# A change to a kernel

A Trainium2 kernel in raw Bass. Each change is traced through the code before it is run; then its result is given, and at the end why.

## The inputs

From the reference program:

~~~python
kernel_name = 'mk_early_fusion_embed_d2_tok_img1024_r4_9e9d65'
~~~

The reference program's inputs, by name, type and shape:

~~~text
x: float32 [32, 3, 128, 128]
x_txt: int32 [32, 128]
L0_tok_W: float32 [768, 256]
L0_tok_b: float32 [256]
L0_txt_weight: float32 [50257, 256]
L0_attn_wq: float32 [256, 256]
L0_attn_wk: float32 [256, 256]
L0_attn_wv: float32 [256, 256]
L0_ffn_w_up: float32 [1024, 256]
L0_ffn_w_down: float32 [256, 1024]
L1_attn_omega: float32 [1, 1, 512]
L1_attn_Win: float32 [1024, 256]
L1_attn_Wl: float32 [512, 512]
L1_attn_bl: float32 [512]
L1_attn_Wv: float32 [512, 512]
L1_attn_bv: float32 [512]
L1_attn_Wout: float32 [256, 512]
L1_ffn_router_indices: int32 [512, 2]
L1_ffn_routing_weights: float32 [512, 8]
L1_ffn_gate_up_proj: float32 [8, 256, 512]
L1_ffn_gate_up_proj_bias: float32 [8, 512]
L1_ffn_down_proj: float32 [8, 256, 256]
L1_ffn_down_proj_bias: float32 [8, 256]
~~~

## The kernel

This version passes the check below. Parts that the changes do not touch are left out, as marked.

~~~python
from contextlib import ExitStack
import concourse.bass as bass
from concourse import mybir
ALU = mybir.AluOpType
ACT = mybir.ActivationFunctionType
F32 = mybir.dt.float32
F32R = mybir.dt.float32r
I32 = mybir.dt.int32
U32 = mybir.dt.uint32
AX_X = mybir.AxisListType.X
P = 128
NB = 32
D = 256
DC = D // P
N_IMG = 64
N_TXT = 128
T = N_IMG + N_TXT
KP = 3 * 16 * 16
KPC = KP // P
FF = 1024
FC = FF // P
G = NB // 2
TILES = 3
GT = TILES * P
DI = 512
# ... lines 26 to 31 left out
MT = 512
LIMIT = 7.0
ALPHA = 1.702
def wait(eng, sem, count):
    if isinstance(count, int) and count <= 0:
        return
    eng.wait_ge(sem, count)
def settle(eng):
    eng.nop(nofuse=True)
# ... lines 41 to 43 left out
def part_a(nc, W, io, consts):
    with ExitStack() as ctx:
# ... lines 46 to 49 left out
        stage = sb("weight_stage", [P, 4 * DI])
        absum, abparts = sb("abs_sum", [P, 4]), sb("abs_sum_parts", [P, 32])
        half_alpha = sb("half_alpha", [P, 2])
        bias_tok = sb("patch_bias", [P, D])
        ids = sb("text_ids", [P, 2, 2], I32)
        tok_h, tok_l = sb("tokW_hi", [P, KPC, D], F32R), sb("tokW_lo", [P, KPC, D], F32R)
        qk_h, qk_l = sb("qk_hi", [P, DC, D], F32R), sb("qk_lo", [P, DC, D], F32R)
# ... lines 57 to 60 left out
        patches = sb("patches", [P, KPC, P])
        pat_h, pat_l = sb("patches_hi", [P, KPC, P], F32R), sb("patches_lo", [P, KPC, P], F32R)
        emb = sb("embedded", [P, 2, TILES, D])
# ... lines 64 to 67 left out
        tT_h, tT_l = sb("tT_hi", [P, DC, GT], F32R), sb("tT_lo", [P, DC, GT], F32R)
# ... lines 69 to 76 left out
        den2, scale2 = sb("ln2_den", [P, TILES]), sb("ln2_scale", [P, TILES])
        xn2 = sb("x2_normed", [P, TILES, D])
        x2_h, x2_l = sb("x2T_hi", [P, DC, GT], F32R), sb("x2T_lo", [P, DC, GT], F32R)
        act = sb("gelu_out", [P, DEEP, GT])
        sq = sb("gelu_sq", [P, DEEP, GT])
        warm, warm_gelu = sb("exp_table_warm", [P, 1]), sb("gelu_table_warm", [P, 1])
# ... lines 83 to 85 left out
        wq, wk = (flat_act[:, i * DC * D:(i + 1) * DC * D].rearrange("p (a b) -> p a b", a=DC) for i in range(2))
        tern_tmp = sq[:].rearrange("p a b -> p (a b)")[:, 0:1024]
        vec, soft = sb("channel_vectors", [P, 3, IC]), sb("softplus", [P, 7, IC])
        ms, rms = sb("rms_mean", [P, TILES]), sb("rms_root", [P, TILES])
        rden, rscale = sb("rms_den", [P, TILES]), sb("rms_scale", [P, TILES])
        ps = ctx.enter_context(nc.psum_tensor("psA", [P, 8, 512], F32))
# ... lines 92 to 100 stand in the diff
                pT_lo pv_done rinv_done h1_done ln2_stats ln2_aggr ln2_pair ln2_roots ln2_den ln2_scale ln2_out
                x2T_done x2_hi x2_lo up_done gelu_done sq_done ffn_hi ffn_lo ffn_lo_v sqsum_done ss_done ms_done rms_done
                warmed gelu_warmed rden_done rscale_done down_done h2_done stored
                vec_in c1 c2 c3 c4 c5 c6 c7 c8 rows_out raw_in""".split():
# ... lines 105 to 107 left out
        chunks = []
        for src, hi, lo in ((io["tokW"], tok_h, tok_l), (io["wvT"], wv_h, wv_l)):
            cols = flat(hi).shape[1]
            for a in range(0, cols, 1024):
                b = min(cols, a + 1024)
# ... lines 113 to 126 stand in the diff
                if prepare is not None and isinstance(g, int):
                    prepare(g)
                for kind, k in order:
                    off = offset.get(kind, 1)
                    if not isinstance(g, int) or 0 <= g + off < G:
                        piece(kind, k, g + off, (sl + off) % 2, half + (sl + off) // 2)
            for g in (-4, -3, -2, -1, 0, 1):
                step(g, g % 2, g // 2)
            with eng.Fori(1, G // 2 - 2) as half_:
                step(2 * half_, 0, half_)
# ... lines 137 to 144 stand in the diff
        lo_pool = [k for k in range(FC) if k not in lo_vector]
        def wait_lo(eng, n, k):
            if k < 0:
                n, k = n - 1, k + FC
            if isinstance(n, int) and n < 0:
                return
            if k in lo_vector:
# ... lines 152 to 192 stand in the diff
                    sp.wait_ge(s["h2_done"], TILES * (n + 1))
                    for j in range(2):
                        sp.dma_start(io["h2"][2 * n + j, 0:N_IMG, :],
                                     h[j * N_IMG:(j + 1) * N_IMG, sl, 0, :]).then_inc(s["stored"], 16)
                        sp.dma_start(io["h2"][2 * n + j, N_IMG:T, :], h[:, sl, 1 + j, :]).then_inc(s["stored"], 16)
            run(sp, piece, prepare)
            sp.wait_ge(s["rows_out"], 16)
            sp.wait_ge(s["raw_in"], 64)
            sp.wait_ge(s["stored"], 64 * G)
        @block.gpsimd
        def _(pool):
            nc.gpsimd.memset(mask[:], 0.0).then_inc(s["mask_zero"], 1)
            pool.wait_ge(s["mask_zero"], 1)
            nc.gpsimd.affine_select(out=mask[:, 0, :], in_=mask[:, 0, :], compare_op=ALU.is_ge, fill=MASKED,
                                    base=0, pattern=[[-1, D]], channel_multiplier=1).then_inc(s["mask_zero"], 1)
            pool.wait_ge(s["mask_zero"], 2)
            nc.gpsimd.affine_select(out=mask[:, 0, 0:N_IMG], in_=mask[:, 0, 0:N_IMG], compare_op=ALU.is_ge,
                                    fill=MASKED, base=N_IMG - 1, pattern=[[0, N_IMG]],
                                    channel_multiplier=-1).then_inc(s["mask_zero"], 1)
            nc.gpsimd.memset(mask[:, 1, N_IMG:2 * N_IMG], MASKED)
            nc.gpsimd.memset(mask[:, 2, 0:N_IMG], MASKED)
# ... lines 214 to 229 stand in the diff
                                            ALU.subtract).then_inc(s["ffn_lo"], 1)
                if kind == "patch_split":
                    pool.wait_ge(s["patch_hi"], n + 1)
                    nc.gpsimd.tensor_tensor(pat_l[:], patches[:], pat_h[:].bitcast(F32),
                                            ALU.subtract).then_inc(s["patch_lo"], 1)
                if kind == "root1":
                    pool.wait_ge(s["ln_aggr"], n + 1)
                    settle(pool)
                    nc.gpsimd.tensor_scalar(ve[:], moments[:, :, 1], LN_EPS, None, ALU.add).then_inc(s["ln_ve"], 1)
# ... lines 239 to 241 left out
                if kind == "rscale":
# ... lines 243 to 245 left out
                if kind == "root2":
                    pool.wait_ge(s["ln2_aggr"], n + 1)
                    settle(pool)
                    nc.gpsimd.tensor_scalar(pair[:, 0, :], moments2[:, :, 1], 0.0, None, ALU.add)
                    nc.gpsimd.tensor_scalar(pair[:, 1, :], moments2[:, :, 1], LN_EPS, None,
                                            ALU.add).then_inc(s["ln2_pair"], 1)
# ... lines 252 to 274 stand in the diff
                nc.scalar.activation(out, in_, ACT.Copy).then_inc(done, 1)
            def square(n, k):
                j = FC * n + k
# ... lines 278 to 280 left out
                    out = sqsum[:]
                else:
                    wait(sc, s["sqsum_done"], (FC - 1) * n + k - DEEP)
# ... lines 284 to 289 stand in the diff
                    wait_lo(sc, n, k - DEEP)
                    wait(sc, s["sq_done"], j + 1 - DEEP)
                    nc.scalar.activation(act[:, k % DEEP, :], ps[:, 6 + k % 2, 0:GT], ACT.Gelu).then_inc(s["gelu_done"], 1)
# ... lines 293 to 296 left out
                if kind == "exp_table":
                    wait(sc, s["warmed"], n)
                    nc.scalar.activation(warm[:], ones[:, 0:1], ACT.Exp).then_inc(s["warmed"], 1)
                if kind == "gelu_table":
                    wait(sc, s["gelu_warmed"], n)
                    nc.scalar.activation(warm_gelu[:], ones[:, 0:1], ACT.Gelu).then_inc(s["gelu_warmed"], 1)
                if kind == "exp":
# ... lines 304 to 309 left out
                if kind == "pT_split":
                    hi(pT_h[:], ps[:, 0:2, :].rearrange("p a b -> p (a b)")[:, 0:5 * P]
                       .rearrange("p (a b) -> p a b", a=5), s["pT_hi"], s["pT_done"], s["pv_done"], n)
                if kind == "x_split":
                    hi(xT_h[:], XT[:, :, 0:GT], s["x_hi"], s["xT_done"], s["v_done"], n)
                if kind == "t_split":
                    hi(tT_h[:], ps[:, 2:4, 0:GT], s["t_hi"], s["t_done"], s["score_done"], n)
                if kind == "v_split":
                    hi(v_h[:], VO[:, 0:TILES * D].rearrange("p (a b) -> p a b", a=TILES), s["v_hi"], s["v_done"],
                       s["pv_done"], n)
                if kind == "x2_split":
                    sc.wait_ge(s["x2T_done"], n + 1)
                    wait(sc, s["up_done"], FC * n)
                    nc.scalar.activation(x2_h[:], XT[:, :, 0:GT], ACT.Copy).then_inc(s["x2_hi"], 1)
# ... lines 324 to 336 stand in the diff
                v.wait_ge(s["w_alpha"], n + 1)
                for part in range(2):
# ... lines 339 to 348 stand in the diff
            def softplus():
                omega = vec[:, 0, :]
                v.wait_ge(s["vec_in"], 16)
                nc.vector.scalar_tensor_tensor(out=soft[:, 0, :], in0=omega, scalar=-1.0, in1=omega, op0=ALU.mult,
                                               op1=ALU.max).then_inc(s["c1"], 1)
                v.wait_ge(s["c2"], 1)
                nc.vector.tensor_scalar(soft[:, 2, :], soft[:, 1, :], 1.0, None, ALU.add).then_inc(s["c3"], 1)
                v.wait_ge(s["c3"], 1)
                v.wait_ge(s["c4"], 1)
                nc.vector.tensor_scalar(soft[:, 4, :], soft[:, 2, :], -1.0, None, ALU.add).then_inc(s["c5"], 1)
                v.wait_ge(s["c5"], 1)
                nc.vector.tensor_scalar(soft[:, 5, :], soft[:, 4, :], 0.0, None, ALU.is_equal).then_inc(s["c5"], 1)
                v.wait_ge(s["c5"], 2)
                nc.vector.tensor_tensor(soft[:, 4, :], soft[:, 4, :], soft[:, 5, :], ALU.add).then_inc(s["c5"], 1)
                nc.vector.tensor_tensor(soft[:, 3, :], soft[:, 3, :], soft[:, 5, :], ALU.add).then_inc(s["c5"], 1)
                v.wait_ge(s["c5"], 4)
                nc.vector.reciprocal(soft[:, 6, :], soft[:, 4, :]).then_inc(s["c6"], 1)
                nc.vector.tensor_tensor(soft[:, 2, :], soft[:, 1, :], soft[:, 3, :], ALU.mult).then_inc(s["c6"], 1)
                v.wait_ge(s["c6"], 2)
                nc.vector.tensor_tensor(soft[:, 0, :], soft[:, 2, :], soft[:, 6, :], ALU.mult).then_inc(s["c7"], 1)
                v.wait_ge(s["c7"], 1)
                nc.vector.scalar_tensor_tensor(out=soft[:, 1, :], in0=omega, scalar=0.0, in1=soft[:, 0, :], op0=ALU.max,
                                               op1=ALU.add).then_inc(s["c7"], 1)
# ... lines 372 to 391 stand in the diff
            def piece(kind, k, n, sl, half):
                if kind == "gelu":
                    j = FC * n + k
# ... lines 395 to 398 left out
                    if k in lo_vector:
                        v.wait_ge(s["ffn_hi"], j + 1)
                        nc.vector.tensor_tensor(act_l[:, k, :], act[:, k % DEEP, :], act_h[:, k, :].bitcast(F32),
                                                ALU.subtract).then_inc(s["ffn_lo_v"], 1)
                if kind == "add":
# ... lines 404 to 406 left out
                    nc.vector.tensor_tensor(sqsum[:], sqsum[:], sq[:, k % DEEP, :], ALU.add).then_inc(s["sqsum_done"], 1)
                if kind == "x_split":
                    lo(xT_l[:], XT[:, :, 0:GT], xT_h[:].bitcast(F32), s["x_hi"], s["x_lo"], n)
                if kind == "t_split":
                    lo(tT_l[:], ps[:, 2:4, 0:GT], tT_h[:].bitcast(F32), s["t_hi"], s["t_lo"], n)
                if kind == "v_split":
                    lo(v_l[:], VO[:, 0:TILES * D].rearrange("p (a b) -> p a b", a=TILES), v_h[:].bitcast(F32),
                       s["v_hi"], s["v_lo"], n)
                if kind == "x2_split":
                    lo(x2_l[:], XT[:, :, 0:GT], x2_h[:].bitcast(F32), s["x2_hi"], s["x2_lo"], n)
                if kind == "pT_split":
# ... lines 418 to 429 stand in the diff
                    settle(v)
                    for i in range(TILES):
                        last = nc.vector.tensor_tensor_reduce(prob[:, i, :], SC[:, i * D:(i + 1) * D], mask[:, i, :],
                                                              1.0, MASKED, ALU.add, ALU.max, rowmax[:, i:i + 1])
                    last.then_inc(s["max_done"], 1)
                    v.wait_ge(s["max_done"], n + 1)
                    nc.vector.tensor_scalar(negmax[:], rowmax[:], -1.0, None, ALU.mult).then_inc(s["negmax_done"], 1)
                if kind == "emb":
                    v.wait_ge(s["tok_done"], n + 1)
                    wait(v, s["h1_done"], n - 1)
                    nc.vector.tensor_tensor(emb[:, sl, 0, :], ps[:, 2, 0:D], bias_tok[:], ALU.add).then_inc(s["emb_img"], 1)
                    v.wait_ge(text_in[sl], 32 * (half + 1))
                    v.wait_ge(s["emb_img"], n + 1)
                    for i in range(TILES):
                        last = nc.vector.bn_stats(stats[:, i, :], emb[:, sl, i, :])
                    last.then_inc(s["ln_stats"], 1)
                    v.wait_ge(s["ln_stats"], n + 1)
                    settle(v)
# ... lines 448 to 450 left out
                if kind == "apply1":
# ... lines 452 to 458 left out
                if kind == "ss":
                    v.wait_ge(s["ss_done"], n + 1)
                    nc.vector.tensor_scalar(ms[:], ps[:, 5, D:D + TILES], 1.0 / FF, None, ALU.mult).then_inc(s["ms_done"], 1)
                if kind == "h1":
# ... lines 463 to 469 left out
                    last.then_inc(s["h1_done"], 1)
                    v.wait_ge(s["h1_done"], n + 1)
# ... lines 472 to 479 left out
                if kind == "rscale":
                    v.wait_ge(s["rms_done"], n + 1)
                    nc.vector.tensor_scalar(rden[:], rms[:], RMS_EPS, None, ALU.add).then_inc(s["rden_done"], 1)
                    v.wait_ge(s["rden_done"], n + 1)
                    nc.vector.reciprocal(rscale[:], rden[:]).then_inc(s["rscale_done"], 1)
                if kind == "scale2":
                    v.wait_ge(s["ln2_roots"], n + 1)
                    nc.vector.scalar_tensor_tensor(out=den2[:], in0=roots[:, 1, :], scalar=RMS_EPS, in1=roots[:, 0, :],
                                                   op0=ALU.mult, op1=ALU.add).then_inc(s["ln2_den"], 1)
                    v.wait_ge(s["ln2_den"], n + 1)
                    nc.vector.reciprocal(scale2[:], den2[:]).then_inc(s["ln2_scale"], 1)
                    v.wait_ge(s["ln2_scale"], n + 1)
                    wait(v, s["x2T_done"], n)
                    for i in range(TILES):
                        last = nc.vector.tensor_scalar(xn2[:, i, :], h[:, sl, i, :], moments2[:, i, 0:1],
                                                       scale2[:, i:i + 1], ALU.subtract, ALU.mult)
                    last.then_inc(s["ln2_out"], 1)
                if kind == "h2":
# ... lines 498 to 500 left out
                    nc.vector.scalar_tensor_tensor(out=h[:, sl, k, :], in0=ps[:, 6 + k // 2, (k % 2) * D:(k % 2 + 1) * D],
                                                   scalar=rscale[:, k:k + 1], in1=h[:, sl, k, :], op0=ALU.mult,
                                                   op1=ALU.add).then_inc(s["h2_done"], 1)
# ... lines 504 to 517 stand in the diff
                return last
            def three(lh, ll, rh, rl, chunks_):
                return [t for k in chunks_ for t in ((lh(k), rh(k)), (lh(k), rl(k)), (ll(k), rh(k)))]
            def turn(x, done):
                for i in range(TILES):
                    for c in range(DC):
                        last = nc.tensor.transpose(XT[:, c, i * P:(i + 1) * P], x[:, i, c * P:(c + 1) * P], ident[:])
                last.then_inc(done, 1)
            def keys(x, k, i):
                if i < 2:
# ... lines 528 to 543 stand in the diff
                    product(ps[:, 6 + k % 2, 0:GT],
                            [(w[:, kk, k * P:(k + 1) * P], x[:, kk, :]) for kk in range(DC) for x in (x2_h, x2_l)]
                            ).then_inc(s["up_done"], 1)
                if kind == "down":
                    if k < 2:
                        pe.wait_ge(s["gelu_done"], FC * n + 7)
                    else:
# ... lines 551 to 556 stand in the diff
                                                    x[:, c, k * P:(k + 1) * P], dn_w[:, c, :],
                                                    start=(c == 0 and x is act_h), stop=(c == FC - 1 and x is act_l))
                    if k > 0:
                        last.then_inc(s["down_done"], 1)
                if kind == "ss":
                    pe.wait_ge(s["sqsum_done"], (FC - 1) * (n + 1))
                    pe.wait_ge(s["h1_done"], existing(n + 1))
                    for i in range(TILES):
                        last = nc.tensor.matmul(ps[:, 5, D + i:D + i + 1], sqsum[:, i * P:(i + 1) * P], ones[:, 0:1],
                                                start=True, stop=True)
                    last.then_inc(s["ss_done"], 1)
                if kind == "tok":
                    pe.wait_ge(s["patch_lo"], n + 1)
                    wait(pe, s["max_done"], n)
                    if isinstance(n, int) and n == 0:
                        pe.wait_ge(s["w_lo"], 2)
                    product(ps[:, 2, 0:D], three(lambda c: pat_h[:, c, :], lambda c: pat_l[:, c, :],
                                                 lambda c: tok_h[:, c, :], lambda c: tok_l[:, c, :],
                                                 range(KPC))).then_inc(s["tok_done"], 1)
                if kind == "xT":
# ... lines 577 to 579 left out
                if kind == "t":
                    pe.wait_ge(s["x_lo"], n + 1)
                    pe.wait_ge(s["emb_img"], n + 1)
                    if isinstance(n, int) and n == 0:
                        pe.wait_ge(s["qk_ready"], 2)
# ... lines 585 to 590 left out
                if kind == "v":
                    pe.wait_ge(s["x_lo"], n + 1)
                    wait(pe, s["h1_done"], n)
                    wait(pe, s["ms_done"], n - 1)
                    if isinstance(n, int) and n == 0:
                        pe.wait_ge(s["w_lo"], 3)
# ... lines 597 to 602 left out
                if kind == "score":
                    pe.wait_ge(s["t_lo"], n + 1)
                    for i in range(TILES):
                        last = product(SC[:, i * D:(i + 1) * D],
                                       three(lambda c: tT_h[:, c, i * P:(i + 1) * P],
                                             lambda c: tT_l[:, c, i * P:(i + 1) * P],
                                             lambda c: keys(xT_h, c, i), lambda c: keys(xT_l, c, i), range(DC)))
                    last.then_inc(s["score_done"], 1)
                if kind == "pT":
# ... lines 612 to 618 left out
                if kind == "pv":
# ... lines 620 to 625 left out
                                           (pT_h[:, blk, :], v_h[:, kt, :]), (pT_h[:, blk, :], v_l[:, kt, :]),
                                           (pT_l[:, blk, :], v_h[:, kt, :]))])
                    last.then_inc(s["pv_done"], 1)
                if kind == "x2T":
# ... lines 630 to 636 stand in the diff
    SQRT_HALF = 0.5 ** 0.5
    with ExitStack() as ctx:
        def sb(name, shape, dt=F32):
            return ctx.enter_context(nc.sbuf_tensor(name, shape, dt))
        ident, ones, halfpow = consts.ident, consts.ones, consts.halfpow
        nat = sb("B_Win_rows", [P, IC, D])
        in_h, in_l = sb("Win_hi", [P, DC, 2 * DI], F32R), sb("Win_lo", [P, DC, 2 * DI], F32R)
        l_h, l_l = sb("Wl_Win_hi", [P, DC, DI], F32R), sb("Wl_Win_lo", [P, DC, DI], F32R)
        v_h, v_l = sb("Wv_Win_hi", [P, DC, DI], F32R), sb("Wv_Win_lo", [P, DC, DI], F32R)
# ... lines 646 to 656 left out
        x_h, x_l = sb("B_x_hi", [P, 2, DC, P], F32R), sb("B_x_lo", [P, 2, DC, P], F32R)
# ... lines 658 to 661 left out
        stage = sb("B_stage", [P, 2, 4, DI])
# ... lines 663 to 668 left out
        ps = ctx.enter_context(nc.psum_tensor("psB", [P, 8, 512], F32))
# ... lines 670 to 709 left out
        def _(sp):
            def load(j):
                wait_stored(sp, j - R_RES)
                sp.dma_start(res[:, j % R_RES, :], io["h2"][:, 4 * j:4 * j + 4, :]).then_inc(res_in[j % 8], 16)
            for j in range(2):
                load(j)
            sp.dma_start(rows[:].rearrange("p k c -> p (k c)"),
                         W.rows.to_broadcast([P, 3 * DI])).then_inc(s["rows_in"], 16)
            for j in range(2, 4):
                load(j)
            for i in range(FIRST, LAST):
                if has(i - 2):
# ... lines 722 to 724 left out
                    sp.dma_start(io["out"][:, 4 * j:4 * j + 4, :], res[:, j % R_RES, :]).then_inc(stored[j % 4], 16)
                if has(i + 9):
                    load(i + 9)
                if has(i + 2):
# ... lines 729 to 733 left out
                    for g in range(IC):
                        sp.dma_start(ring[g * NB:(g + 1) * NB, j % R_RING].rearrange("b r w c -> b (r w c)"),
                                     stage[:, j % 2, :, g * P:(g + 1) * P]).then_inc(arrived[j % 4], 16)
# ... lines 737 to 739 left out
        def _(pool):
            def weight_lo(n):
                lo, hi, raw = ((in_l[:, 0], in_h[:, 0], W.raw_in[:, 0]), (in_l[:, 1], in_h[:, 1], W.raw_in[:, 1]),
                               (out_l[:], out_h[:], W.raw_out[:]))[n]
                pool.wait_ge(s["w_hi"], n + 1)
                nc.gpsimd.tensor_tensor(lo, raw, hi.bitcast(F32), ALU.subtract).then_inc(s["w_lo"], 1)
            for i in range(FIRST, LAST):
                if has(i - 1):
# ... lines 748 to 750 left out
                    nc.gpsimd.tensor_tensor(y[:, j % 2], ring[:, j % R_RING, :, GATE, :], hs[:, j % 2],
                                            ALU.mult).then_inc(s["y"], 1)
# ... lines 753 to 758 left out
                if has(i + 1):
# ... lines 760 to 762 left out
                    nc.gpsimd.tensor_tensor(lu[:, j % 2], ring[:, j % R_RING, :, LAM, :], ring[:, j % R_RING, :, U, :],
                                            ALU.mult).then_inc(s["lu"], 1)
                if has(i + 5):
# ... lines 766 to 768 left out
                    nc.gpsimd.tensor_scalar(nmean[:], moments[:, 0:1], -1.0, None, ALU.mult).then_inc(s["ve"], 1)
# ... lines 770 to 774 left out
                    nc.gpsimd.tensor_tensor(shift[:, j % 2:j % 2 + 1], nmean[:], rstd[:, j % 2:j % 2 + 1],
                                            ALU.mult).then_inc(s["shift"], 1)
# ... lines 777 to 787 left out
        def _(sc):
            nc.scalar.activation(warm[:], ones[:, 0:1], ACT.Tanh)
            for h in range(2):
                sc.wait_ge(s["nat_ps"], h + 1)
                nc.scalar.activation(nat[:, 2 * h:2 * h + 2, :].rearrange("p a b -> p (a b)"), ps[:, STATE + h, :],
                                     ACT.Copy).then_inc(s["nat_ready"], 1)
            for c in range(DC):
                nc.scalar.activation(in_h[:, c], W.raw_in[:, c], ACT.Copy).then_inc(s["w_hi"], 1)
            def merged(n):
                sc.wait_ge(s["m_ps"], n + 1)
                nc.scalar.activation((l_h, v_h)[n // 2][:, n % 2, :], ps[:, MERGE[n], :], ACT.Copy).then_inc(s["m_hi"], 1)
            def prefill_l(j):
                wait(sc, s["u"], j)
                nc.scalar.activation(ps[:, bank("l", j), :], l_row, ACT.Copy).then_inc(s["bias_l"], 1)
            for i in range(FIRST, LAST):
                if has(i + 2):
# ... lines 804 to 806 left out
                    nc.scalar.activation(th_z[:], ps[:, bank("z", j), :], ACT.Tanh, scale=0.5).then_inc(s["tanh_z"], 1)
                if has(i + 3):
# ... lines 809 to 812 left out
                    nc.scalar.activation(ps[:, bank("v", j), :], v_row, ACT.Copy).then_inc(s["bias_v"], 1)
                if has(i - 1):
# ... lines 815 to 817 left out
                    nc.scalar.activation(hs[:, j % 2].rearrange("p a b -> p (a b)"), ps[:, STATE + j % 2, :],
                                         ACT.Copy).then_inc(s["hs"], 1)
                if has(i + 3):
                    j = i + 3
                    sc.wait_ge(s["l"], j + 1)
                    nc.scalar.activation(ps[:, bank("l", j), :], ps[:, bank("l", j), :], ACT.Tanh,
                                         scale=0.5).then_inc(s["tanh_l"], 1)
                if has(i + 4):
                    j = i + 4
                    wait(sc, s["xT"], j - 1)
                    sc.wait_ge(s["shift"], j + 1)
                    nc.scalar.activation(xn[:, j % 2, :], res[:, j % R_RES, :], ACT.Identity,
                                         scale=rstd[:, j % 2:j % 2 + 1],
# ... lines 831 to 837 left out
                if has(i - 1):
# ... lines 839 to 841 left out
                    nc.scalar.activation(y_h[:, j % 2].rearrange("p a b -> p (a b)"), ps[:, TURN, :],
                                         ACT.Copy).then_inc(s["y_hi"], 1)
                if has(i + 4):
                    j = i + 4
                    wait(sc, s["z"], j - 1)
                    sc.wait_ge(s["xT"], j + 1)
                    nc.scalar.activation(x_h[:, j % 2], XT, ACT.Copy).then_inc(s["x_hi"], 1)
                if i == -4:
# ... lines 850 to 854 left out
                    nc.scalar.activation(out_h[:], W.raw_out[:], ACT.Copy).then_inc(s["w_hi"], 1)
                    merged(2)
                    merged(3)
                if has(i + 3):
# ... lines 859 to 861 left out
                    nc.scalar.activation(stage[:, j % 2, U, :], ps[:, bank("v", j), :], ACT.Copy,
                                         scale=rs[:, j % 2:j % 2 + 1]).then_inc(s["u"], 1)
                    sc.wait_ge(s["log_decay"], j + 1)
                    nc.scalar.activation(stage[:, j % 2, LAM, :], u2[:], ACT.Exp).then_inc(s["lam"], 1)
# ... lines 866 to 868 left out
        def _(v):
            nc.vector.tensor_reduce(first[:], ident[:, 0:P:4], AX_X, ALU.add).then_inc(s["first_sum"], 1)
            v.wait_ge(s["first_sum"], 1)
            nc.vector.tensor_scalar(first[:], first[:], -1.0, 1.0, ALU.mult, ALU.add).then_inc(s["first_ready"], 1)
# ... lines 873 to 875 left out
            def merged(n):
                hi, lo = ((l_h, l_l), (v_h, v_l))[n // 2]
                v.wait_ge(s["m_hi"], n + 1)
                nc.vector.tensor_tensor(lo[:, n % 2, :], ps[:, MERGE[n], :], hi[:, n % 2, :].bitcast(F32),
                                        ALU.subtract).then_inc(s["m_lo"], 1)
            def ahead(t):
# ... lines 882 to 886 left out
                nc.vector.tensor_tensor_reduce(prod[:], ring[:, j % R_RING, k, U, :], previous(j, k), 1.0, 0.0, ALU.mult,
                                               ALU.add, part[:, t % 2:t % 2 + 1]).then_inc(s["scan"], 1)
                nc.vector.tensor_tensor(state(j, k), ring[:, j % R_RING, k, LAM, :], previous(j, k),
                                        ALU.mult).then_inc(s["scan"], 1)
                v.wait_ge(s["scan"], decayed(t))
                nc.vector.tensor_tensor(state(j, k), state(j, k), ring[:, j % R_RING, k, DRIVE, :],
                                        ALU.subtract).then_inc(s["scan"], 1)
            def step(i, k):
# ... lines 895 to 901 left out
                nc.vector.scalar_tensor_tensor(out=state(i, k), in0=lu[:, i % 2, k, :], scalar=dot[:, t % 2:t % 2 + 1],
                                               in1=state(i, k), op0=ALU.mult, op1=ALU.add).then_inc(s["scan"], 1)
# ... lines 904 to 966 left out
        def _(pe):
# ... lines 968 to 974 left out
            def merge(n):
# ... lines 976 to 1056 left out
def part_c(nc, io, consts):
    MQ = MT // P
    SLOTS = 4
    with ExitStack() as ctx:
# ... lines 1061 to 1074 left out
        raw = sb("C_raw", [P, 2, 6 * D])
        w_h, w_l = sb("C_w_hi", [P, SLOTS, 6 * D], F32R), sb("C_w_lo", [P, SLOTS, 6 * D], F32R)
        gate, up, si, glu = (sb("C_" + x, [P, 2, MT]) for x in ("gate", "up", "silu", "glu"))
        a_h, a_l = sb("C_act_hi", [P, 2, 2, MT], F32R), sb("C_act_lo", [P, 2, 2, MT], F32R)
        ps = ctx.enter_context(nc.psum_tensor("psC", [P, 8, 512], F32))
# ... lines 1080 to 1083 left out
        with nc.Block() as clearing:
            @clearing.sync
            def _(sp):
# ... lines 1087 to 1093 left out
        def _(sp):
# ... lines 1095 to 1105 left out
        def _(pool):
# ... lines 1107 to 1123 left out
        def _(sc):
# ... lines 1125 to 1147 left out
        def _(v):
# ... lines 1149 to 1220 left out
        def _(pe):
# ... lines 1222 to 1244 left out
            def down(e):
# ... lines 1246 to 1267 left out
def program(nc, io):
    with ExitStack() as ctx:
        consts, W = Names(), Names()
        def sb(name, shape, dt=F32):
            return ctx.enter_context(nc.sbuf_tensor(name, shape, dt))
        consts.ident, consts.ones = sb("ident", [P, P]), sb("ones", [P, P])
        consts.halfpow = sb("half_powers", [P, 2, 4])
        W.raw_in, W.raw_out = sb("raw_Win", [P, DC, 2 * DI]), sb("raw_Wout", [P, IC, D])
        W.raw_l, W.raw_v = sb("raw_Wl", [P, IC, DI]), sb("raw_Wv", [P, IC, DI])
        W.rows = nc.dram_tensor("channel_rows", (1, 3 * DI), F32, kind="Internal").ap()
        zeroed = ctx.enter_context(nc.semaphore("ident_zeroed"))
        made = ctx.enter_context(nc.semaphore("consts_made"))
        with nc.Block() as block:
            @block.gpsimd
            def _(pool):
# ... lines 1283 to 1293 left out
def kernel(x, x_txt, L0_tok_W, L0_tok_b, L0_txt_weight, L0_attn_wq, L0_attn_wk, L0_attn_wv, L0_ffn_w_up,
# ... lines 1295 to 1327 left out
    io, ins = {}, {}
    for name, a in arrays.items():
        a = np.ascontiguousarray(np.asarray(a))
        ins[f"in_{name}"] = a
        io[name] = nc.dram_tensor(f"in_{name}", a.shape, mybir.dt.from_np(a.dtype), kind="ExternalInput").ap()
    io["wq"] = io["wq"].rearrange("p (k n) -> p k n", k=DC)
    io["wk"] = io["wk"].rearrange("p (k n) -> p k n", k=DC)
    io["h2"] = nc.dram_tensor("layer0_out", (NB, T, D), F32, kind="Internal").ap()
    io["out"] = nc.dram_tensor("out_dram", (NB, T, D), F32, kind="ExternalOutput").ap()
# ... lines 1337 to 1339 left out
~~~

## The check

Each version is built for the chip and then run in the instruction-level simulator with its race detector on. The run must end, and the outputs must be finite and agree with the reference within bounds. A version can fail by a data race, a semaphore race, a deadlock, NaN or inf, wrong values, a read of memory that it has not written, or a refusal by the build. The simulator fills memory that was never written with NaN and refuses most reads of bytes that still belong to an earlier tile. The race detector takes semaphore waits and drains, with what follows from them, as order. Queue order serves between TensorE's matmuls and transposes, except in the row-tile case below; on another engine it does not order a compute instruction's write after an earlier compute instruction's read, whatever the distance. It also counts as data races, when nothing orders them, two engines on one PSUM bank and 32-partition quadrant, reads included; two matmuls from different row tiles of one tiling mode into one bank and quadrant; and two Pool instructions in which different Q7 cores both read or both write the same 16 partitions, the cores being counted from each operand's start partition. A wait on an engine's compute instruction covers its earlier compute instructions. Most reads of SBUF or PSUM bytes last written under another tensor's name are refused, padding included.

## Change 1, to the kernel above

~~~diff
--- before.py
+++ after.py
@@ -92,9 +92,10 @@
         XT = ps[:, 0:2, :]
         SC = ps[:, 2:4, :].rearrange("p a b -> p (a b)")
         VO = ps[:, 4:6, :].rearrange("p a b -> p (a b)")
+        MERGED = ps[:, 4, :].rearrange("p (a b) -> p a b", a=DC)
         ident, ones, halfpow = consts.ident, consts.ones, consts.halfpow
         s = {}
-        for name in """tern_in stage_in0 stage_in1 ids_in0 ids_in1 w_hi w_lo w_abs_parts w_abs w_alpha w_alpha_ps w_sum w_sign const_in mask_zero mask_ready
+        for name in """tern_in0 tern_in1 stage_in0 stage_in1 stage_in2 ids_in0 ids_in1 w_hi w_lo w_abs_parts w_abs w_alpha w_alpha_ps w_sum w_sign const_in mask_zero mask_ready
                 merge_ps qk_in qk_ready
                 patch_in patch_hi patch_lo tok_done emb_img text_in0 text_in1 ln_stats ln_aggr ln_ve ln_rstd ln_out xT_done
                 x_hi x_lo t_done t_hi t_lo v_done v_hi v_lo score_done max_done negmax_done exp_done pT_done pT_hi
@@ -113,14 +114,14 @@
                 chunks.append((src[:, a:b], flat(hi)[:, a:b], flat(lo)[:, a:b], b - a))
         tern = [(io["upT"], 0, flat(up_w)), (io["downT"], 1, flat(dn_w))]
         block = ctx.enter_context(nc.Block())
-        order = """ids_load exp gelu_table tok ternary.0 up.0 up.1 pT patch_split patch_load emb pT_split root1 gelu.0 gelu.1 v
-                v_split apply1 up.2 up.3 gelu.2 add.1 up.4 pv gelu.3 add.2 xT gelu.4 up.5 x_split ternary.1
-                gelu.5 up.6 add.3 up.7 gelu.6 gelu.7 exp_table t h1 root2 gather t_split add.4 add.5
+        order = """ids_load exp gelu_table tok merge up.0 up.1 pT patch_split patch_load emb pT_split root1 gelu.0 gelu.1 v
+                v_split apply1 qk_split abs_up abs_down up.2 up.3 gelu.2 add.1 up.4 pv gelu.3 add.2 xT gelu.4 up.5 x_split
+                gelu.5 up.6 add.3 up.7 gelu.6 gelu.7 exp_table t h1 root2 gather t_split tern_up tern_down add.4 add.5
                 down.0 down.1 score scale2 add.6 add.7 x2T down.2 max ss x2_split rscale
                 h2.0 h2.1 h2.2""".split()
         order = [(w.split(".")[0], int((w + ".0").split(".")[1])) for w in order]
         offset = {"up": 0, "gelu": 0, "add": 0, "down": 0, "ss": 0, "rscale": 0, "h2": 0, "tok": 2, "emb": 2, "root1": 2, "apply1": 2,
-                  "xT": 2, "x_split": 2, "t": 2, "t_split": 2, "score": 2, "max": 2, "ternary": 2, "patch_load": 4, "ids_load": 3,
+                  "xT": 2, "x_split": 2, "t": 2, "t_split": 2, "score": 2, "max": 2, "abs_up": 2, "abs_down": 1, "tern_up": 2, "tern_down": 1, "merge": 2, "qk_split": 2, "patch_load": 4, "ids_load": 3,
                   "patch_split": 3, "gather": 3}
         def run(eng, piece, prepare=None):
             def step(g, sl, half):
@@ -137,8 +138,7 @@
                 step(2 * half_ + 1, 1, half_)
             for g in range(G - 4, G):
                 step(g, g % 2, g // 2)
-        chunks_of = {-3: (0, 1, 2)}
-        tern_of = {-2: (0, 1)}
+        chunks_of = {-3: (0, 1)}
         def existing(n):
             return min(n + 1, G) if isinstance(n, int) else n + 1
         lo_vector = ()
@@ -152,41 +152,45 @@
                 eng.wait_ge(s["ffn_lo_v"], len(lo_vector) * n + lo_vector.index(k) + 1)
             else:
                 eng.wait_ge(s["ffn_lo"], len(lo_pool) * n + lo_pool.index(k) + 1)
-        stage_in = [s["stage_in0"], s["stage_in1"]]
+        stage_in = [s["stage_in0"], s["stage_in1"], s["stage_in2"]]
         text_in = [s["text_in0"], s["text_in1"]]
         ids_in = [s["ids_in0"], s["ids_in1"]]
-        stage_half = [stage[:, 0:1024], stage[:, 1024:2048]]
+        stage_at = (0, 1024, 1536)
+        raw_tern = [W.raw_l[:].rearrange("p a b -> p (a b)"), W.raw_v[:].rearrange("p a b -> p (a b)")]
+        tern_in = [s["tern_in0"], s["tern_in1"]]
         @block.sync
         def _(sp):
             def prepare(g):
                 if g == -4:
+                    sp.dma_start(ids[:, 0, :], io["ids"][0]).then_inc(ids_in[0], 16)
+                if g == G - 4:
                     sp.dma_start(vec[:], io["vectors"]).then_inc(s["vec_in"], 16)
-                if g == 1:
+                if g == G - 1:
                     sp.wait_ge(s["c8"], 1)
                     sp.dma_start(W.rows[0].rearrange("(k m p) -> p k m", p=P, k=3), vec[:],
                                  allow_slow_non_contiguous=True).then_inc(s["rows_out"], 16)
                 if g == G - 4:
+                    sp.wait_ge(s["w_sum"], 4)
                     for a, b in ((W.raw_in, io["WinT"]), (W.raw_l, io["WlT"]), (W.raw_v, io["WvT"]), (W.raw_out, io["WoutT"])):
                         sp.dma_start(a[:].rearrange("p a b -> p (a b)"), b).then_inc(s["raw_in"], 16)
-                for n in chunks_of.get(g, ()):
-                    src, _, _, cols = chunks[n]
-                    if n >= 2:
-                        sp.wait_ge(s["w_lo"], n - 1)
-                    sp.dma_start(stage_half[n % 2][:, 0:cols], src).then_inc(stage_in[n % 2], 16)
                 if g == -3:
+                    def chunk(n):
+                        src, _, _, cols = chunks[n]
+                        sp.dma_start(stage[:, stage_at[n]:stage_at[n] + cols], src).then_inc(stage_in[n], 16)
+                    chunk(0)
+                    chunk(1)
                     sp.dma_start(wq, io["wq"]).then_inc(s["qk_in"], 16)
                     sp.dma_start(wk, io["wk"]).then_inc(s["qk_in"], 16)
                     sp.dma_start(bias_tok[:], io["tokb"]).then_inc(s["const_in"], 16)
-                for n in tern_of.get(g, ()):
-                    sp.wait_ge(s["w_lo"], 3)
-                    wait(sp, s["w_sum"], 2 * n)
-                    sp.dma_start(stage[:], tern[n][0]).then_inc(s["tern_in"], 16)
+                    chunk(2)
+                    for n in range(2):
+                        sp.dma_start(raw_tern[n], tern[n][0]).then_inc(tern_in[n], 16)
             def piece(kind, k, n, sl, half):
                 if kind == "patch_load":
                     wait(sp, s["patch_lo"], n)
                     wait(sp, s["patch_hi"], n)
                     sp.dma_start(patches[:], io["patches"][n]).then_inc(s["patch_in"], 16)
-                if kind == "ids_load":
+                if kind == "ids_load" and not (isinstance(n, int) and n == 0):
                     wait(sp, text_in[sl], 32 * half)
                     sp.dma_start(ids[:, sl, :], io["ids"][n]).then_inc(ids_in[sl], 16)
                 if kind == "h2" and k == TILES - 1:
@@ -214,16 +218,21 @@
             nc.gpsimd.affine_select(out=mask[:, 1:3, P:2 * P], in_=mask[:, 1:3, P:2 * P], compare_op=ALU.is_ge,
                                     fill=MASKED, base=0, pattern=[[0, 2], [-1, P]],
                                     channel_multiplier=1).then_inc(s["mask_ready"], 1)
+            def gather(n, sl, half):
+                pool.wait_ge(ids_in[sl], 16 * (half + 1))
+                wait(pool, s["h1_done"], n - 1)
+                settle(pool)
+                for j in range(2):
+                    pool.indirect_dma_start(
+                        emb[:, sl, 1 + j, :], None, io["table"],
+                        bass.IndirectOffsetOnAxis(ap=ids[:, sl, j:j + 1], axis=0),
+                    ).then_inc(text_in[sl], 16)
+            def prepare(g):
+                if g == -4:
+                    gather(0, 0, 0)
             def piece(kind, k, n, sl, half):
-                if kind == "gather":
-                    pool.wait_ge(ids_in[sl], 16 * (half + 1))
-                    wait(pool, s["h1_done"], n - 1)
-                    settle(pool)
-                    for j in range(2):
-                        pool.indirect_dma_start(
-                            emb[:, sl, 1 + j, :], None, io["table"],
-                            bass.IndirectOffsetOnAxis(ap=ids[:, sl, j:j + 1], axis=0),
-                        ).then_inc(text_in[sl], 16)
+                if kind == "gather" and not (isinstance(n, int) and n == 0):
+                    gather(n, sl, half)
                 if kind == "gelu" and k in lo_pool:
                     pool.wait_ge(s["ffn_hi"], FC * n + k + 1)
                     nc.gpsimd.tensor_tensor(act_l[:, k, :], act[:, k % DEEP, :], act_h[:, k, :].bitcast(F32),
@@ -252,23 +261,23 @@
                     pool.wait_ge(s["ln2_pair"], n + 1)
                     nc.gpsimd.tensor_tensor(roots[:], pair[:], halfpow[:, 0:1, 0:TILES].to_broadcast([P, 2, TILES]),
                                             ALU.pow).then_inc(s["ln2_roots"], 1)
-            run(pool, piece)
+            run(pool, piece, prepare)
         @block.scalar
         def _(sc):
             def prepare(g):
-                if g == -2:
+                if g == G - 1:
                     sc.wait_ge(s["c1"], 1)
                     nc.scalar.activation(soft[:, 1, :], soft[:, 0, :], ACT.Exp, scale=-1.0).then_inc(s["c2"], 1)
                     sc.wait_ge(s["c3"], 1)
                     nc.scalar.activation(soft[:, 3, :], soft[:, 2, :], ACT.Ln).then_inc(s["c4"], 1)
+                    wait(sc, s["gelu_warmed"], G)
+                    nc.scalar.activation(warm_gelu[:], ones[:, 0:1], ACT.Gelu)
                 for n in chunks_of.get(g, ()):
-                    _, hi_, _, cols = chunks[n]
-                    sc.wait_ge(stage_in[n % 2], 16 * (n // 2 + 1))
-                    nc.scalar.activation(hi_, stage_half[n % 2][:, 0:cols], ACT.Copy).then_inc(s["w_hi"], 1)
-                if g == -3:
-                    sc.wait_ge(s["merge_ps"], 1)
-                    nc.scalar.activation(qk_h[:], SC[:, 0:DC * D].rearrange("p (a b) -> p a b", a=DC), ACT.Copy,
-                                         scale=float(D) ** -0.5).then_inc(s["qk_ready"], 1)
+                    chunk_hi(n)
+            def chunk_hi(n):
+                _, hi_, _, cols = chunks[n]
+                sc.wait_ge(stage_in[n], 16)
+                nc.scalar.activation(hi_, stage[:, stage_at[n]:stage_at[n] + cols], ACT.Copy).then_inc(s["w_hi"], 1)
             def hi(out, in_, done, got, freed, n):
                 sc.wait_ge(got, n + 1)
                 wait(sc, freed, n)
@@ -284,6 +293,10 @@
                     out = sq[:, k % DEEP, :]
                 nc.scalar.activation(out, act[:, k % DEEP, :], ACT.Square).then_inc(s["sq_done"], 1)
             def piece(kind, k, n, sl, half):
+                if kind == "qk_split" and isinstance(n, int) and n == 0:
+                    sc.wait_ge(s["merge_ps"], 1)
+                    nc.scalar.activation(qk_h[:], MERGED, ACT.Copy, scale=float(D) ** -0.5).then_inc(s["qk_ready"], 1)
+                    chunk_hi(2)
                 if kind == "gelu":
                     j = FC * n + k
                     sc.wait_ge(s["up_done"], j + 1)
@@ -324,13 +337,15 @@
             run(sc, piece, prepare)
         @block.vector
         def _(v):
-            def ternary(n):
-                out = tern[n][2]
-                v.wait_ge(s["tern_in"], 16 * (n + 1))
-                nc.vector.tensor_reduce(abparts[:], stage[:].rearrange("p (a b) -> p a b", a=32), AX_X, ALU.add,
+            def abs_sum(n):
+                raw = raw_tern[n]
+                v.wait_ge(tern_in[n], 16)
+                nc.vector.tensor_reduce(abparts[:], raw.rearrange("p (a b) -> p a b", a=32), AX_X, ALU.add,
                                         apply_absolute_value=True).then_inc(s["w_abs_parts"], 1)
                 v.wait_ge(s["w_abs_parts"], n + 1)
                 nc.vector.tensor_reduce(absum[:, n:n + 1], abparts[:], AX_X, ALU.add).then_inc(s["w_abs"], 1)
+            def ternary(n):
+                raw, out = raw_tern[n], tern[n][2]
                 v.wait_ge(s["w_alpha_ps"], n + 1)
                 nc.vector.tensor_scalar(half_alpha[:, n:n + 1], ps[:, 7, n:n + 1], 0.5 / (D * FF), None,
                                         ALU.mult).then_inc(s["w_alpha"], 1)
@@ -339,10 +354,10 @@
                     col = slice(1024 * part, 1024 * part + 1024)
                     k = 2 * n + part
                     wait(v, s["w_sum"], k)
-                    nc.vector.tensor_scalar(tern_tmp, stage[:, col], -1.0, half_alpha[:, n:n + 1], ALU.mult,
+                    nc.vector.tensor_scalar(tern_tmp, raw[:, col], -1.0, half_alpha[:, n:n + 1], ALU.mult,
                                             ALU.is_gt).then_inc(s["w_sign"], 1)
                     v.wait_ge(s["w_sign"], k + 1)
-                    last = nc.vector.scalar_tensor_tensor(out=out[:, col], in0=stage[:, col],
+                    last = nc.vector.scalar_tensor_tensor(out=out[:, col], in0=raw[:, col],
                                                           scalar=half_alpha[:, n:n + 1], in1=tern_tmp,
                                                           op0=ALU.is_gt, op1=ALU.subtract)
                     last.then_inc(s["w_sum"], 1)
@@ -372,20 +387,24 @@
                 v.wait_ge(s["c7"], 2)
                 nc.vector.tensor_scalar(vec[:, 0, :], soft[:, 1, :], -C_DECAY / 2, None, ALU.mult).then_inc(s["c8"], 1)
             def prepare(g):
+                if g == G - 1:
+                    softplus()
+                if g == -3:
+                    patch_hi(0)
+                for n in chunks_of.get(g, ()):
+                    chunk_lo(n)
                 if g == -2:
-                    softplus()
-                for n in chunks_of.get(g, ()):
-                    _, hi_, lo_, cols = chunks[n]
-                    v.wait_ge(s["w_hi"], n + 1)
-                    nc.vector.tensor_tensor(lo_, stage_half[n % 2][:, 0:cols], hi_.bitcast(F32),
-                                            ALU.subtract).then_inc(s["w_lo"], 1)
-                if g == -3:
-                    v.wait_ge(s["qk_ready"], 1)
-                    nc.vector.scalar_tensor_tensor(out=qk_l[:], in0=SC[:, 0:DC * D].rearrange("p (a b) -> p a b", a=DC),
-                                                   scalar=float(D) ** -0.5, in1=qk_h[:].bitcast(F32), op0=ALU.mult,
-                                                   op1=ALU.subtract).then_inc(s["qk_ready"], 1)
                     v.wait_ge(s["const_in"], 16)
                     v.wait_ge(s["mask_ready"], 1)
+            def chunk_lo(n):
+                _, hi_, lo_, cols = chunks[n]
+                v.wait_ge(s["w_hi"], n + 1)
+                nc.vector.tensor_tensor(lo_, stage[:, stage_at[n]:stage_at[n] + cols], hi_.bitcast(F32),
+                                        ALU.subtract).then_inc(s["w_lo"], 1)
+            def patch_hi(n):
+                v.wait_ge(s["patch_in"], 16 * (n + 1))
+                wait(v, s["tok_done"], n)
+                nc.vector.tensor_copy(pat_h[:], patches[:]).then_inc(s["patch_hi"], 1)
             def lo(out, in_, hi_, got, done, n):
                 v.wait_ge(got, n + 1)
                 nc.vector.tensor_tensor(out, in_, hi_, ALU.subtract).then_inc(done, 1)
@@ -418,12 +437,18 @@
                     lo(pT_l[:], ps[:, 0:2, :].rearrange("p a b -> p (a b)")[:, 0:5 * P]
                        .rearrange("p (a b) -> p a b", a=5), pT_h[:].bitcast(F32), s["pT_hi"], s["pT_lo"], n)
                     nc.vector.reciprocal(rinv[:], rowsum[:]).then_inc(s["rinv_done"], 1)
-                if kind == "patch_split":
-                    v.wait_ge(s["patch_in"], 16 * (n + 1))
-                    wait(v, s["tok_done"], n)
-                    nc.vector.tensor_copy(pat_h[:], patches[:]).then_inc(s["patch_hi"], 1)
-                if kind == "ternary" and isinstance(n, int) and n == 0:
-                    ternary(k)
+                if kind == "qk_split" and isinstance(n, int) and n == 0:
+                    v.wait_ge(s["qk_ready"], 1)
+                    nc.vector.scalar_tensor_tensor(out=qk_l[:], in0=MERGED, scalar=float(D) ** -0.5,
+                                                   in1=qk_h[:].bitcast(F32), op0=ALU.mult,
+                                                   op1=ALU.subtract).then_inc(s["qk_ready"], 1)
+                    chunk_lo(2)
+                if kind == "patch_split" and not (isinstance(n, int) and n == 0):
+                    patch_hi(n)
+                if kind in ("abs_up", "abs_down") and isinstance(n, int) and n == 0:
+                    abs_sum(("abs_up", "abs_down").index(kind))
+                if kind in ("tern_up", "tern_down") and isinstance(n, int) and n == 0:
+                    ternary(("tern_up", "tern_down").index(kind))
                 if kind == "max":
                     v.wait_ge(s["score_done"], n + 1)
                     wait(v, s["pT_done"], n)
@@ -504,14 +529,6 @@
             run(v, piece, prepare)
         @block.tensor
         def _(pe):
-            def prepare(g):
-                if g == -3:
-                    pe.wait_ge(s["qk_in"], 32)
-                    for m in range(DC):
-                        for k in range(DC):
-                            last = nc.tensor.matmul(SC[:, m * D:(m + 1) * D], wq[:, k, m * P:(m + 1) * P], wk[:, k, :],
-                                                    start=(k == 0), stop=(k == DC - 1))
-                    last.then_inc(s["merge_ps"], 1)
             def product(out, terms):
                 for n, (a, b) in enumerate(terms):
                     last = nc.tensor.matmul(out, a, b, start=(n == 0), stop=(n == len(terms) - 1))
@@ -528,16 +545,24 @@
                     return x[:, k, 0:2 * P]
                 return x[:, k, :].rearrange("p (t c) -> p t c", t=TILES)[:, 0:3:2, :]
             def piece(kind, k, n, sl, half):
-                if kind == "ternary" and isinstance(n, int) and n == 0:
-                    pe.wait_ge(s["w_abs"], k + 1)
-                    nc.tensor.matmul(ps[:, 7, k:k + 1], ones[:], absum[:, k:k + 1], start=True,
+                if kind == "merge" and isinstance(n, int) and n == 0:
+                    pe.wait_ge(s["qk_in"], 32)
+                    for m in range(DC):
+                        for c in range(DC):
+                            last = nc.tensor.matmul(MERGED[:, m, :], wq[:, c, m * P:(m + 1) * P], wk[:, c, :],
+                                                    start=(c == 0), stop=(c == DC - 1))
+                    last.then_inc(s["merge_ps"], 1)
+                if kind in ("tern_up", "tern_down") and isinstance(n, int) and n == 0:
+                    q = ("tern_up", "tern_down").index(kind)
+                    pe.wait_ge(s["w_abs"], q + 1)
+                    nc.tensor.matmul(ps[:, 7, q:q + 1], ones[:], absum[:, q:q + 1], start=True,
                                      stop=True).then_inc(s["w_alpha_ps"], 1)
                 if kind == "up":
                     if k < 2:
                         wait(pe, s["h2_done"], TILES * n - 1 + k)
                         pe.wait_ge(s["x2_lo"], n + 1)
                         if isinstance(n, int) and n == 0 and k == 0:
-                            pe.wait_ge(s["w_sum"], 4)
+                            pe.wait_ge(s["w_sum"], 2)
                     else:
                         pe.wait_ge(s["gelu_done"], FC * n + k - 1)
                     w = up_w[:]
@@ -551,6 +576,8 @@
                         pe.wait_ge(s["gelu_done"], FC * n + FC)
                     for c in range(FC):
                         if k == 0:
+                            if c == 0 and isinstance(n, int) and n == 0:
+                                pe.wait_ge(s["w_sum"], 4)
                             wait_lo(pe, n, c)
                         for x in (act_h, act_l):
                             last = nc.tensor.matmul(ps[:, 6 + k // 2, (k % 2) * D:(k % 2 + 1) * D],
@@ -630,7 +657,7 @@
                     pe.wait_ge(s["ln2_out"], n + 1)
                     pe.wait_ge(s["x_lo"], existing(n + 1))
                     turn(xn2, s["x2T_done"])
-            run(pe, piece, prepare)
+            run(pe, piece)
 def part_b(nc, W, io, consts):
     TT = T // 4
     R_RES, R_RING = 12, 4
~~~

### Trace

1. Hunks in order.
- Names: `MERGED` is bank 4 as [P,2,256]. `tern_in` is split in two and `stage_in2` is added.
- Order/offset: `merge`, `qk_split`, `abs_up`, `tern_up` (offset 2) and `abs_down`, `tern_down` (offset 1) replace `ternary`. `chunks_of` keeps 0 and 1 at g=-3, and `tern_of` goes.
- SP: ids 0 loads at g=-4, `vec` at G-4, rows at G-1. A `w_sum` wait precedes the raw loads. `stage` gets three disjoint places, and the ternary raws go to `W.raw_l`, `W.raw_v`.
- Pool: gather 0 moves to `prepare(-4)`.
- Scalar: softplus work moves to G-1 with a Gelu rewarm. `qk_split` reads `MERGED`, then `chunk_hi(2)`.
- Vector: `ternary` splits into `abs_sum` and `ternary`. Softplus moves to G-1, `patch_hi(0)` to `prepare(-3)`, and `qk_split` appears.
- PE: merge moves to g=-2, the alpha matmul to `tern_*`. `up` waits `w_sum` 2, `down.0` waits 4.

2. Stage. `tok_h` has 6*256=1536 columns, giving chunks of 1024 and 512; `wv` gives 512. At `stage_at` 0, 1024, 1536 they cover 0-1024, 1024-1536 and 1536-2048 of 2048. No bytes are reused, so the dropped `w_lo` wait before chunk 2 has nothing left to guard. Each chunk has its own semaphore, waited at 16. `w_hi` reaches 1, 2 at g=-3 and 3 in `qk_split`, and `chunk_lo(n)` waits n+1. `tok` 0 needs only tokW and waits `w_lo` 2; `v` 0 at g=-1 waits 3. Closed.

3. ids and gather. Piece n=0 at g=-3 had sl=(1+3)%2=0 and half=-2+2=0, so `gather(0, 0, 0)` matches it. Pool waits `ids_in[0]` 16, which SP's `prepare(-4)` supplies with no wait in front. Two gathers give `text_in[0]`=32, and `emb` 0 waits 32. ids 2 at g=-1 waits `text_in[0]` 32 before overwriting slot 0. Both n=0 pieces are skipped, so nothing is counted twice.

4. Patches. `patch_load` 0 is at g=-4. Vector `prepare(-3)` waits `patch_in` 16 and makes `patch_hi` 1. Pool's `patch_split` 0 at g=-3 makes `patch_lo` 1. SP's `patch_load` 1 at g=-3 waits for both, after a `prepare` that issues DMAs without any wait. Vector at g=-2 has `patch_hi(1)`, waiting `patch_in` 32 and `tok_done` 1. `tok` 0 is first on PE at g=-2 and needs `patch_lo` 1 and `w_lo` 2, both from g=-3. No cycle.

5. Merge in bank 4. Does another engine or a later matmul meet bank 4 too early? PE waits `qk_in` 32 and fills columns 0-255, then 256-511. The second group's `start` clears bits of a group that has ended; by the Trainium skill's PSUM page bits are cleared, not data. Scalar reads after `merge_ps` 1, Vector after `qk_ready` 1, so the two readers are ordered. PE's next writer of bank 4 is `v` 0 at g=-1, behind `t` 0 at g=-2, which holds `pe.wait_ge(s["qk_ready"], 2)`. Both readers are finished by then. `tok` 0 uses bank 2, now free of the merge. Closed by that wait.

6. wq and wk alias `act`. They are read by merge at g=-2. The first `act` write is gelu.0 of n=0 at g=0, behind `up_done` 1, a later PE instruction. Closed.

7. g=-2 order.
- PE: tok, merge, xT, t, tern_up, score.
- Scalar: qk_split, x_split, t_split.
- Vector: patch_split 1, emb, apply1, qk_split, abs_up, x_split, t_split, tern_up, max.

Vector's `qk_split` needs Scalar's, which needs merge, which sits before xT. `abs_up` needs only `tern_in0`, issued at g=-3. PE `tern_up` waits `w_abs` 1, earlier on Vector; Vector's `tern_up` waits `w_alpha_ps` 1. t precedes tern_up on PE, and t_split precedes tern_up on Vector. No loop of waits.

8. g=-1 order. Vector has `abs_down` (`tern_in1`) early; PE's `tern_down` after t 1 waits `w_abs` 2; Vector's `tern_down` waits `w_alpha_ps` 2, then `w_sum` 2 and 3. Score 1 and x2T 0 follow. No loop.

9. `abparts` reuse: does the second `abs_sum` overwrite it while the first's second reduce may still read? Queue order alone is not enough. Between them on Vector is `v.wait_ge(s["w_alpha_ps"], 1)` in `tern_up`, and PE's matmul behind it waited `w_abs` 1. That orders the read before the write.

10. Bank 7. Vector reads `ps[:, 7, 0:1]` at g=-2 and PE writes column 1 at g=-1. PE waits `w_abs` 2, incremented by a Vector instruction after that read. The write's `start` leaves column 0's data alone, and it is already used. Closed.

11. The relaxed `up` wait. `tern_tmp` is the first 1024 columns of `sq`. With only `w_sum` 2 awaited, can up.0, gelu.0 and Square of n=0 overwrite `sq` while `tern_down` reads it, or can up.1 write bank 7 beside the alpha read? up.0 also has `pe.wait_ge(s["x2_lo"], n + 1)`. `x2_lo` 1 comes from Vector's `x2_split` of n=0 at g=-1, later in the order than `tern_down`. A wait on it covers Vector's earlier instructions, so `w_sum` is already 4. Square follows through `up_done` and Gelu. Closed. `down.0` at c=0 explicitly waits `w_sum` 4 for `dn_w`.

12. Raw reuse. `W.raw_l` holds 4*512=2048 columns, the width formerly taken by `stage[:]`. The names read are the names the DMAs wrote. The abs reduce splits 2048 as 32 by 64, and parts 0 and 1 cover 0-1024 and 1024-2048. At G-4 SP waits `w_sum` 4, covering every Vector read of both tensors, before loading WlT and WvT. Part B finds the final weights after `raw_in` 64.

13. Late softplus. `vec` is loaded at G-4=12 and `vec_in` 16 is awaited at G-1=15. At 15 SP waits c8 before its last store; Vector's `softplus()` is in its own `prepare(15)` and exchanges c1-c4 with Scalar's `prepare(15)`. Step 14 on Vector and Scalar needs nothing from step 15, since SP's remaining pieces there are stores. `patch_load` has ended by then. c1 through c8 are unchanged in count. `rows_out` 16 is still waited at the end.

14. Rewarm. `gelu_table` has offset 1, so n=0..15 run at g=-1..14 and `gelu_warmed` is 16 before `prepare(15)`. The extra write of `warm_gelu` waits for G=16, which orders the write after write. Nothing reads it, and no later piece writes it, as n=16 is skipped.

15. Mask and bias. Vector waits `const_in` and `mask_ready` at `prepare(-2)`, before `emb` 0 and `max` 0, their first users. The new pieces fail `isinstance(n, int)` in the Fori and n==0 elsewhere, so each runs once.

16. Space and semaphores: no new SBUF; the list grows by two to 90 names for this part, of the 256 on the core, of which some are reserved. New operands of Scalar and Vector are in SBUF or PSUM, and no Pool operand is in PSUM. `chunk_hi`, `chunk_lo` and `patch_hi` are defined before `run` calls them.

17. Weighing. No fault was found. The riskiest access is Square's write of `sq` over `tern_tmp` with `up` waiting only `w_sum` 2; `x2_lo` closes it. Next is `MERGED` in bank 4, closed by `qk_ready` 2. The residue is in omitted lines such as xT, v and h1. The forecast is that the version passes.

Verdict before the run: it passes the check (chance of passing: 90 in 100).

### Result

The version passed the check. It also gave the right result on a Trainium2 chip.

## Why change 1 passed

A near version failed with a semaphore race:

~~~text
SemaphoreRace: Activation (I-672) waits for semaphore $104 A_stage_in0 >= 16, which can be met by SP (I-78) (incremented it to 16) and also by SP (I-83) (incremented it to 32): on hardware the wait may pass after either.
~~~

From that version to this one (the hunks that bear on the fault; 7 others are left out):

~~~diff
--- before.py
+++ after.py
@@ -96,5 +96,5 @@
         ident, ones, halfpow = consts.ident, consts.ones, consts.halfpow
         s = {}
-        for name in """tern_in0 tern_in1 stage_in0 stage_in1 ids_in0 ids_in1 w_hi w_lo w_abs_parts w_abs w_alpha w_alpha_ps w_sum w_sign const_in mask_zero mask_ready
+        for name in """tern_in0 tern_in1 stage_in0 stage_in1 stage_in2 ids_in0 ids_in1 w_hi w_lo w_abs_parts w_abs w_alpha w_alpha_ps w_sum w_sign const_in mask_zero mask_ready
                 merge_ps qk_in qk_ready
                 patch_in patch_hi patch_lo tok_done emb_img text_in0 text_in1 ln_stats ln_aggr ln_ve ln_rstd ln_out xT_done
@@ -153,5 +153,5 @@
             else:
                 eng.wait_ge(s["ffn_lo"], len(lo_pool) * n + lo_pool.index(k) + 1)
-        stage_in = [s["stage_in0"], s["stage_in1"]]
+        stage_in = [s["stage_in0"], s["stage_in1"], s["stage_in2"]]
         text_in = [s["text_in0"], s["text_in1"]]
         ids_in = [s["ids_in0"], s["ids_in1"]]
@@ -177,5 +177,5 @@
                     def chunk(n):
                         src, _, _, cols = chunks[n]
-                        sp.dma_start(stage[:, stage_at[n]:stage_at[n] + cols], src).then_inc(stage_in[n % 2], 16)
+                        sp.dma_start(stage[:, stage_at[n]:stage_at[n] + cols], src).then_inc(stage_in[n], 16)
                     chunk(0)
                     chunk(1)
@@ -277,5 +277,5 @@
             def chunk_hi(n):
                 _, hi_, _, cols = chunks[n]
-                sc.wait_ge(stage_in[n % 2], 16 * (n // 2 + 1))
+                sc.wait_ge(stage_in[n], 16)
                 nc.scalar.activation(hi_, stage[:, stage_at[n]:stage_at[n] + cols], ACT.Copy).then_inc(s["w_hi"], 1)
             def hi(out, in_, done, got, freed, n):
~~~

The easiest place to break was the weight staging. SP issues `chunk(0)`, `chunk(1)`, the `wq`, `wk` and `bias_tok` loads, then `chunk(2)`, with no wait between them.

The near version gave `chunk(2)` the semaphore `stage_in[n % 2]`, so chunks 0 and 2 both raised `A_stage_in0`. Activation's first wait, for 16, could then be met by either increment. The message names I-78 (to 16) and I-83 (to 32). Counting the six DMAs in issue order makes these the loads of chunk 0 and chunk 2.

The old kernel had the same sharing but put `sp.wait_ge(s["w_lo"], n - 1)` before chunk 2. That ordered its increment after Activation's wait for 16.

This version drops that wait safely. `stage_in[n]` with `sc.wait_ge(stage_in[n], 16)` leaves one DMA per semaphore, and `stage_at = (0, 1024, 1536)` with widths 1024, 512 and 512 leaves no shared bytes.

The deciding rule is in the message. The Trainium skill's DMA page gives the chip reason: two in-flight DMAs on one semaphore can fill a count before the first has fully landed. `qk_in` is also shared, but it is waited only at its full 32.

The looser `w_sum` wait at `up` holds through `x2_lo`, which Vector raises after `tern_down`.

The trace in hindsight. The forecast was right. Step 2 decided it: three disjoint ranges, and "Each chunk has its own semaphore, waited at 16", the exact difference from the near version. It named the lost `w_lo` wait only as a guard on bytes, without saying that it had also ordered the shared increments. Recounted: widths 1024, 512 and 512; 90 semaphore names; `w_sum` 2 and 3 in `tern_down`; `gelu_warmed` 16 before `prepare(15)`. Step 11 rests partly on left-out lines around Square, as step 17 admits for other pieces. The passing run settles those doubts for the checker, and the reported chip result was right too. No second fault was named.

To carry over. When a wait before a reused staging buffer is dropped because the buffers no longer overlap, check whether it also ordered two DMA increments of one semaphore. If it did, each DMA in flight needs its own semaphore, or the only wait must be for their full sum, or the later increment must be ordered in another way after the wait or after the increments that the wait counts.
